# A change to a kernel

A Trainium2 kernel in raw Bass. Each change is traced through the code before it is run; then its result is given, and at the end why.

## The inputs

The reference program's inputs, by name, type and shape:

~~~text
L0_attn_hidden_states: float32 [4, 256, 256]
L0_attn_in_proj_w: float32 [1344, 256]
L0_attn_conv_w: float32 [768, 4]
L0_attn_conv_b: float32 [768]
L0_attn_dt_bias: float32 [64]
L0_attn_A_log: float32 [64]
L0_attn_D: float32 [64]
L0_attn_norm_w: float32 [512]
L0_attn_out_proj_w: float32 [256, 512]
L0_ffn_gate_weight: float32 [32, 256]
L0_ffn_gate_up_proj: float32 [32, 192, 256]
L0_ffn_down_proj: float32 [32, 256, 96]
L0_ffn_similarity: float32 [32, 32]
L1_attn_W_qkvz: float32 [256, 12288]
L1_attn_W_ba: float32 [256, 64]
L1_attn_conv_w: float32 [8192, 4]
L1_attn_dt_bias: float32 [32]
L1_attn_A_log: float32 [32]
L1_attn_norm_w: float32 [128]
L1_attn_W_out: float32 [4096, 256]
L1_ffn_router_weight: float32 [64, 256]
L1_ffn_gate_up_proj: float32 [64, 256, 192]
L1_ffn_down_proj: float32 [64, 96, 256]
~~~

## The kernel

This version passes the check below. Parts that the changes do not touch are left out, as marked.

~~~python
import itertools
from contextlib import ExitStack
import numpy as np
import concourse.bass as bass
from concourse import mybir
F32 = mybir.dt.float32
BF16 = mybir.dt.bfloat16
I32 = mybir.dt.int32
U32 = mybir.dt.uint32
ALU = mybir.AluOpType
ACT = mybir.ActivationFunctionType
AX = mybir.AxisListType
# ... lines 13 to 32 left out
class Memory:
    def __init__(self, nc, ctx):
# ... lines 35 to 43 left out
        self.identb = self.sb("identb", [P, P], BF16)
# ... lines 45 to 47 left out
        self.bank = [ctx.enter_context(nc.psum_tensor(f"bank{k}", [P, 512], F32)) for k in range(8)]
# ... lines 49 to 52 left out
    def keep_busy(self, count, bank=7):
# ... lines 54 to 94 left out
def layernorm(nc, mem, name, out=None):
# ... lines 96 to 100 left out
        root, shift = sb("root", [P, TILES]), sb("shift", [P, TILES])
        by_act = [3, 6, 7]
        by_dve = [i for i in range(TILES) if i not in by_act]
        stage = Stage(nc, name)
        step = Count(stage.sem("step"))
        have_var, have_std, have_shift, x_dve, x_act, xt_psum, xt_copied, stored = (
            stage.sem(n) for n in ("var", "std", "shift", "x_dve", "x_act", "xt_psum", "xt_copied", "stored"))
        def wait_tile(eng, i):
            if i in by_act:
                eng.wait_ge(x_act, by_act.index(i) + 1)
            else:
                eng.wait_ge(x_dve, by_dve.index(i) + 1)
        with nc.Block() as block:
            @block.vector
            def _(dve):
                nc.vector.tensor_scalar(std[:], mv[:, :, 1], LN_EPS, None, ALU.add).then_inc(have_var, 1)
                dve.wait_ge(have_std, 1)
                step.inc(nc.vector.reciprocal(rstd[:], root[:]))
                step.wait(dve)
                nc.vector.scalar_tensor_tensor(out=shift[:], in0=mv[:, :, 0], scalar=-1.0, in1=rstd[:],
                                               op0=ALU.mult, op1=ALU.mult).then_inc(have_shift, 1)
                for i in by_dve:
                    nc.vector.tensor_scalar(mem.X[:, i, :], mem.R[:, i, :], mv[:, i, 0:1], rstd[:, i:i + 1],
                                            ALU.subtract, ALU.mult).then_inc(x_dve, 1)
            @block.scalar
            def _(act):
                act.wait_ge(have_var, 1)
                nc.scalar.activation(root[:], std[:], ACT.Sqrt).then_inc(have_std, 1)
                act.wait_ge(have_shift, 1)
                for i in by_act:
                    nc.scalar.activation(mem.X[:, i, :], mem.R[:, i, :], ACT.Identity, scale=rstd[:, i:i + 1], bias=shift[:, i:i + 1]).then_inc(x_act, 1)
                if out is None:
                    for n in range(KT * TILES // 4):
                        act.wait_ge(xt_psum, n + 1)
                        k, half = n % KT, n // KT
                        nc.scalar.copy(mem.XT[:, k, half * 512:half * 512 + 512], mem.bank[n][:]).then_inc(xt_copied, 1)
                    act.wait_ge(xt_copied, KT * TILES // 4)
            if out is None:
                @block.tensor
                def _(pe):
                    mem.keep_busy(LN_BUSY)
                    for n in range(KT * TILES // 4):
                        k, half = n % KT, n // KT
                        for q in range(4):
                            i = 4 * half + q
                            wait_tile(pe, i)
                            last = nc.tensor.transpose(mem.bank[n][:, q * P:(q + 1) * P],
                                                       mem.X[:, i, k * P:(k + 1) * P], mem.ident)
                        last.then_inc(xt_psum, 1)
            else:
                @block.sync
                def _(sp):
                    o = out.rearrange("(i p) d -> p i d", p=P)
                    for i in range(TILES):
                        wait_tile(sp, i)
                        sp.dma_start(o[:, i, :], mem.X[:, i, :]).then_inc(stored, 16)
                    sp.wait_ge(stored, 16 * TILES)
        stage.close()
A_IN, A_HEADS, A_HD, A_STATE, A_TAPS = 512, 64, 8, 128, 4
A_CONV = A_IN + 2 * A_STATE
A_CT = A_CONV // P
A_CB = A_IN // P
A_PROJ = A_IN + A_CONV + A_HEADS
A_GROUPS = A_HEADS // 4
A_RING = 4
A_ROWS = 27
BF16_BLOCKED = 0xFF62
A_INDICATED = 15
A_SLOT = 160
A_BLOCKED = -3e38
A_TILE_ORDER = (0, 2, 4, 6, 1, 3, 5, 7)
A_UNITS = [(ct, half) for ct in (4, 5, 0, 1, 2, 3) for half in range(2)]
A_GATES = [(cb, half) for half in range(2) for cb in range(A_CB)]
BF16_ONE, BF16_MINUS_ONE = 0x3F80, 0xBF80
def decay_indicator():
    out = np.zeros((A_INDICATED, 4, P), np.uint16)
    for row in range(12):
        out[row, row % 4] = BF16_MINUS_ONE
    for k in range(3):
        out[12 + k, :, 32 * k:32 * k + 32] = BF16_BLOCKED
    return out.reshape(A_INDICATED, 4 * P)
def later_blocks():
    out = np.zeros((3, P), np.uint16)
    for k in range(3):
        out[k, 32 * k + 32:] = BF16_ONE
    return out
def mamba(nc, mem, dram):
    with ExitStack() as ctx:
        def sb(n, shape, dt=F32):
            return ctx.enter_context(nc.sbuf_tensor(f"a_{n}", shape, dt))
        stage = Stage(nc, "a")
        sem = stage.sem
        bank = mem.bank
        U16 = mybir.dt.uint16
        win = sb("win", [P, KT, A_PROJ])
        wout = sb("wout", [P, A_CB, DM])
        small = sb("small", [P, A_CT * A_TAPS + A_CT + 2 * A_CB])
        convw = small[:, 0:A_CT * A_TAPS].rearrange("p (c w) -> p c w", w=A_TAPS)
        convb = small[:, A_CT * A_TAPS:A_CT * A_TAPS + A_CT]
        normw = small[:, A_CT * A_TAPS + A_CT:A_CT * A_TAPS + A_CT + A_CB]
        dcol = small[:, A_CT * A_TAPS + A_CT + A_CB:]
        rows = sb("rows", [P, 2, A_HEADS])
        cv = sb("cv", [P, A_RING, 512])
        xbc = sb("xbc", [P, A_CT, TOK])
        gate = sb("gate", [P, A_CB, TOK])
        btok = sb("btok", [P, BATCH, A_STATE])
        dt, da = sb("dt", [P, TILES, A_HEADS]), sb("da", [P, TILES, A_HEADS])
        sp1, sp2 = sb("sp1", [P, TILES, A_HEADS]), sb("sp2", [P, TILES, A_HEADS])
        ea = sb("ea", [P, A_HEADS])
        dap = sb("dap", [P, TILES, A_HEADS])
        dawide = sb("dawide", [P, BATCH, A_IN])
        dend = sb("dend", [P, BATCH, A_HEADS])
        gt = sb("gt", [P, TILES, P])
        parts = sb("parts", [P, 3, 512], BF16)
        rest = sb("rest", [P, 512])
        left = sb("left", [P, A_CB, TILES, P], BF16)
        right = sb("right", [P, A_CB, TILES, 4, P], BF16)
        xz = sb("xz", [P, 2, 16 * A_SLOT])
        blocked = sb("blocked", [P, P], BF16)
        xdd = sb("xdd", [P, A_IN])
        state = sb("state", [P, A_IN])
        ebt = sb("ebt", [P, A_CB, P])
        offb = sb("offb", [P, BATCH, A_CB, P])
        wt = sb("wt", [P, A_RING, 4, P])
        xd = sb("xd", [P, 2, A_CB, P])
        hy, sq = (cv[:, k, :].rearrange("p (c t) -> p c t", c=A_CB) for k in range(2))
        ones, half_neg = sb("ones", [P, 1]), sb("half_neg", [P, 1])
        ms, rstd = sb("ms", [P, TILES]), sb("rstd", [P, TILES])
        got_xt, got_x, got_c, got_rows, got_small, got_wout = (
            sem(f"got_{n}") for n in ("xt", "x", "c", "rows", "small", "wout"))
        got_win = [sem(f"got_win{k}") for k in range(3)]
        parts_out, parts_in, ind_in = sem("parts_out"), sem("parts_in"), sem("ind_in")
        stats_made = sem("stats_made")
        mask_made, warm_made = sem("mask_made"), sem("warm_made")
        filled, xz_zero, wout_ready = sem("filled"), sem("xz_zero"), sem("wout_ready")
        dt_psum, soft_in, soft, dt_ready, da_ready = (sem(n) for n in ("dt_psum", "soft_in", "soft", "dt_ready", "da_ready"))
        dap_ready, dawide_ready = sem("dap_ready"), sem("dawide_ready")
        cum_psum, rest_ready, parts_made, dend_psum, dend_ready, dd_ready = (
            sem(n) for n in ("cum_psum", "rest_ready", "parts_made", "dend_psum", "dend_ready", "dd_ready"))
        proj, tap0, tap, conv, silu, gsilu = (sem(n) for n in ("proj", "tap0", "tap", "conv", "silu", "gsilu"))
        btok_psum, btok_ready, g_psum, gt_ready = (sem(n) for n in ("btok_psum", "btok_ready", "g_psum", "gt_ready"))
        d_ready, e_ready, w_ready, y_part, y_used = (sem(n) for n in ("d_ready", "e_ready", "w_ready", "y_part", "y_used"))
        tr_psum, xz_ready, xdd_ready, st_psum, st_copied = (
            sem(n) for n in ("tr_psum", "xz_ready", "xdd_ready", "st_psum", "st_copied"))
        ebt_psum, ebt_ready, off_psum, off_used = (sem(n) for n in ("ebt_psum", "ebt_ready", "off_psum", "off_used"))
        xd_ready, xd_scaled, hg_ready, sq_ready, out_psum, ms_ready, rstd_ready, r_ready = (
            sem(n) for n in ("xd_ready", "xd_scaled", "hg_ready", "sq_ready", "out_psum", "ms_ready", "rstd_ready", "r_ready"))
        G, S, NB = A_GROUPS, TILES, BATCH
        U = len(A_UNITS)
        tile_of = A_TILE_ORDER
        xdone = [sum(t % 2 for t in tile_of[:s]) + s for s in range(S + 1)]
        tok = lambda i: slice(i * P, (i + 1) * P)
# ... lines 253 to 259 stand in the diff
            def _(sp):
                wv = dram["a_win"].rearrange("(k p) n -> p k n", p=P)
                sp.dma_start(mem.XT[:], dram["xT"].rearrange("(k p) t -> p k t", p=P)).then_inc(got_xt, 16)
                sp.dma_start(rows[:], dram["a_rows"].partition_broadcast(P)).then_inc(got_rows, 16)
                sp.dma_start(win[:, :, A_IN:2 * A_IN], wv[:, :, A_IN:2 * A_IN]).then_inc(got_win[1], 16)
                sp.dma_start(win[:, :, 0:A_IN], wv[:, :, 0:A_IN]).then_inc(got_win[2], 16)
                sp.dma_start(mem.X[:], dram["x"].rearrange("(i p) d -> p i d", p=P)).then_inc(got_x, 16)
                sp.dma_start(wout[:], dram["a_wout"].rearrange("(k p) n -> p k n", p=P)).then_inc(got_wout, 16)
                sp.wait_ge(filled, 2)
                for r in range(4):
                    sp.dma_start(right[32 * r + 12:32 * r + A_ROWS, :, :, :, :].rearrange("p c i q t -> p (c i) (q t)").bitcast(U16),
                                 dram["a_ind"].unsqueeze(1).to_broadcast([A_INDICATED, A_CB * TILES, 4 * P])).then_inc(ind_in, 16)
                    sp.dma_start(left[32 * r + 24:32 * r + A_ROWS, :, :, :].rearrange("p c i t -> p (c i) t").bitcast(U16),
                                 dram["blocks"].unsqueeze(1).to_broadcast([3, A_CB * TILES, P])).then_inc(ind_in, 16)
                cs = dram["a_cum"]
                sp.wait_ge(parts_made, 3)
                for k in range(3):
                    for odd in range(2):
                        dst = cs[k].rearrange("h (b o t) -> h b o t", o=2, t=P)[:, :, odd, :]
                        sp.dma_start(dst, parts[64 * odd:64 * odd + 64, k, :].rearrange("p (b t) -> p b t", b=BATCH)).then_inc(parts_out, 16)
                sp.wait_ge(parts_out, 16 * 6)
                for r in range(4):
                    src = cs.rearrange("k (r q c) n -> r k q (c n)", r=4, q=4)[r]
                    sp.dma_start(left[32 * r + 12:32 * r + 24, :, :, :].rearrange("p c i t -> p (c i t)"), src).then_inc(parts_in, 16)
                    for q in range(4):
                        src = cs.rearrange("k (r q c) (i t) -> r q k (c i) t", r=4, q=4, t=P)[r, q]
                        sp.dma_start(right[32 * r + 3 * q:32 * r + 3 * q + 3, :, :, q, :].rearrange("p c i t -> p (c i) t"),
                                     src).then_inc(parts_in, 16)
                sp.wait_ge(ind_in, 16 * 8)
                sp.wait_ge(parts_in, 16 * 20)
                sp.wait_ge(got_wout, 16)
            @block.tensor
            def _(pe):
                pe.wait_ge(warm_made, 1)
                mem.keep_busy(LOAD_BUSY)
                pe.wait_ge(got_xt, 16)
                pe.wait_ge(got_win[0], 16)
                for i in range(TILES):
                    for k in range(KT):
                        last = nc.tensor.matmul(bank[6][:, i * A_HEADS:(i + 1) * A_HEADS], mem.XT[:, k, tok(i)],
                                                win[:, k, A_PROJ - A_HEADS:], start=k == 0, stop=k == KT - 1)
                last.then_inc(dt_psum, 1)
                def project(n, col):
                    half = (A_UNITS + A_GATES)[n][1]
                    if A_RING <= n < U + A_RING:
                        pe.wait_ge(conv, n - A_RING + 1)
                    elif n >= U + A_RING:
                        pe.wait_ge(gsilu, n - U - A_RING + 1)
                    for k in range(KT):
                        last = nc.tensor.matmul(bank[n % A_RING][:], win[:, k, col:col + P],
                                                mem.XT[:, k, half * 512:half * 512 + 512], start=k == 0, stop=k == KT - 1)
                    last.then_inc(proj, 1)
                for n in range(4):
                    project(n, A_IN + A_UNITS[n][0] * P)
                pe.wait_ge(got_c, 16)
                pe.wait_ge(dap_ready, 4)
                for i in range(TILES):
                    odd = i % 2
                    last = nc.tensor.matmul(bank[7][64 * odd:64 * odd + 64, tok(i // 2)], dap[:, i, :], mem.incl, start=True, stop=True)
                last.then_inc(cum_psum, 1)
                nc.tensor.matmul(bank[4][:, 0:NB * A_HEADS], mem.later,
                                 da[:].rearrange("p (b o) h -> p b o h", o=2)[:, :, 0, :], start=True, stop=True).then_inc(dend_psum, 1)
                pe.wait_ge(got_win[1], 16)
                for n in range(4, U):
                    project(n, A_IN + A_UNITS[n][0] * P)
                pe.wait_ge(silu, 4)
                for b in range(NB):
                    last = nc.tensor.transpose(bank[5][:, tok(b)], xbc[:, 4, b * SEQ:b * SEQ + P], mem.ident)
                last.then_inc(btok_psum, 1)
                pe.wait_ge(parts_made, 3)
                for n in range(2):
                    for q in range(4):
                        i = 4 * n + q
                        last = nc.tensor.matmul(bank[6 + n][:, tok(q)], xbc[:, 4, tok(i)], xbc[:, 5, tok(i)], start=True, stop=True)
                    last.then_inc(g_psum, 1)
                pe.wait_ge(got_win[2], 16)
                for n in range(U, U + len(A_GATES)):
                    project(n, A_GATES[n - U][0] * P)
                def decay(at):
                    s, g = divmod(at, G)
                    cb, r = divmod(g, 4)
                    strip = slice(32 * r, 32 * r + A_ROWS)
# ... lines 342 to 348 stand in the diff
                    cb, r = divmod(g, 4)
                    u = s % 2
                    for q in range(4):
                        base = (4 * cb + q) * A_SLOT + 32 * r
                        last = nc.tensor.matmul(bank[4 + u][32 * q:32 * q + 32, tok(cb)], xz[:, u, base:base + 32],
                                                wt[:, at % A_RING, q, :], start=r == 0, stop=r == 3)
                    last.then_inc(y_part, 1)
                def turn(s):
                    for c in range(A_CB):
                        last = nc.tensor.transpose(bank[7][:, tok(c)], xbc[:, c, tok(tile_of[s])], mem.ident)
                    last.then_inc(tr_psum, 1)
                def project_out(s):
                    pe.wait_ge(hg_ready, s + 1)
                    pe.wait_ge(sq_ready, s + 1)
                    if s:
                        pe.wait_ge(r_ready, s)
                    for c in range(A_CB):
                        last = nc.tensor.matmul(summed(s), sq[:, c, :], ones[:], start=c == 0, stop=c == A_CB - 1)
                    if s == S - 1:
                        last.then_inc(sum_psum, 1)
                    for c in range(A_CB):
                        last = nc.tensor.matmul(bank[6][:, 0:DM], gate[:, c, tok(tile_of[s])], wout[:, c, :], start=c == 0, stop=c == A_CB - 1)
                    last.then_inc(out_psum, 1)
                pe.wait_ge(gt_ready, 2)
                pe.wait_ge(silu, U)
                turn(0)
                pe.wait_ge(mask_made, 1)
                pe.wait_ge(ind_in, 16 * 8)
                pe.wait_ge(parts_in, 16 * 20)
                for at in range(A_RING):
                    pe.wait_ge(gsilu, A_RING + at + 1)
                    decay(at)
                mem.keep_busy(LOOP_BUSY, bank=6)
                pe.wait_ge(dend_ready, 1)
                pe.wait_ge(btok_ready, 1)
                pe.wait_ge(wout_ready, 1)
                pe.wait_ge(xz_ready, 1)
                for s in range(S):
                    b = s
                    for g in range(G):
                        at = s * G + g
                        pe.wait_ge(w_ready, at + 1)
                        if at + A_RING < S * G:
                            decay(at + A_RING)
                        if g == 0 and s >= 2:
                            pe.wait_ge(y_used, s - 1)
                        heads(at)
                        if s < NB and g == 1:
                            pe.wait_ge(xdd_ready, s + 1)
                            nc.tensor.matmul(bank[7][:], btok[:, b, :], xdd[:], start=True, stop=True).then_inc(st_psum, 1)
                        if s < NB and g == 4:
                            pe.wait_ge(st_copied, s + 1)
                            pe.wait_ge(dawide_ready, b + 1)
                            for c in range(A_CB):
                                last = nc.tensor.matmul(bank[7][:, tok(c)], dawide[:, b, tok(c)], mem.incl, start=True, stop=True)
                            last.then_inc(ebt_psum, 1)
                        if s < NB and g == 7:
                            pe.wait_ge(ebt_ready, s + 1)
                            for c in range(A_CB):
                                last = nc.tensor.matmul(bank[7][:, tok(c)], state[:, tok(c)], xbc[:, 5, tok(2 * b + 1)], start=True, stop=True)
                            last.then_inc(off_psum, 1)
                        if s and g == 8:
                            project_out(s - 1)
                        if s + 1 < S and g == 10:
                            if s < NB:
                                pe.wait_ge(off_used, s + 1)
                            else:
                                pe.wait_ge(xz_ready, s + 1)
                            turn(s + 1)
                    if s + 1 < S:
                        pe.wait_ge(xz_ready, s + 2)
                pe.wait_ge(r_ready, S - 1)
                mem.keep_busy(LOOP_BUSY, bank=6)
                project_out(S - 1)
            @block.scalar
            def _(act):
                wv = dram["a_win"].rearrange("(k p) n -> p k n", p=P)
                act.dma_start(win[:, :, 2 * A_IN:], wv[:, :, 2 * A_IN:]).then_inc(got_win[0], 16)
                act.dma_start(small[:], dram["a_small"]).then_inc(got_small, 16)
                act.dma_start(mem.consts[:], dram["consts"]).then_inc(got_c, 16)
                def first_tap(n):
                    ct = A_UNITS[n][0]
                    act.wait_ge(proj, n + 1)
                    if n >= A_RING:
                        act.wait_ge(silu, n - A_RING + 1)
                    nc.scalar.activation(cv[:, n % A_RING, :], bank[n % A_RING][:], ACT.Copy,
                                         scale=convw[:, ct, A_TAPS - 1:A_TAPS]).then_inc(tap0, 1)
                def silu_unit(n):
                    ct, half = A_UNITS[n]
                    act.wait_ge(conv, n + 1)
                    nc.scalar.activation(xbc[:, ct, half * 512:half * 512 + 512], cv[:, n % A_RING, :], ACT.Silu,
# ... lines 440 to 454 left out
                for n in range(U, U + len(A_GATES)):
                    cb, half = A_GATES[n - U]
                    act.wait_ge(proj, n + 1)
                    nc.scalar.activation(gate[:, cb, half * 512:half * 512 + 512], bank[n % A_RING][:], ACT.Silu).then_inc(gsilu, 1)
# ... lines 459 to 465 left out
                for s in range(S):
                    for g in range(G):
                        at = s * G + g
                        act.wait_ge(d_ready, at + 1)
                        nc.scalar.activation(bank[at % A_RING][:], bank[at % A_RING][:], ACT.Exp).then_inc(e_ready, 1)
# ... lines 471 to 475 left out
                        if s < NB and g == 7:
# ... lines 477 to 479 left out
                            nc.scalar.activation(ebt[:], four(bank[7][:]), ACT.Exp).then_inc(ebt_ready, 1)
# ... lines 481 to 484 left out
            def _(pool):
# ... lines 486 to 494 left out
                for b in range(NB):
                    nc.gpsimd.tensor_copy(dawide[:, b, :].rearrange("p (h e) -> p h e", e=A_HD),
                                          da[:, 2 * b + 1, :].unsqueeze(2).to_broadcast([P, A_HEADS, A_HD])).then_inc(dawide_ready, 1)
# ... lines 498 to 500 left out
                nc.gpsimd.tensor_tensor(wout[:], wout[:], normw.unsqueeze(2).to_broadcast([P, A_CB, DM]), ALU.mult).then_inc(wout_ready, 1)
# ... lines 502 to 510 left out
                for s in range(S):
# ... lines 512 to 514 left out
                    ins = nc.gpsimd.tensor_tensor(xd[:, u, :, :], xbc[:, 0:A_CB, tok(i)], dcol.unsqueeze(2).to_broadcast([P, A_CB, P]), ALU.mult)
# ... lines 516 to 527 left out
            def _(dve):
# ... lines 529 to 531 left out
                def taps(n):
                    ct = A_UNITS[n][0]
                    acc, src = batches(cv[:, n % A_RING, :]), batches(bank[n % A_RING][:])
# ... lines 535 to 545 left out
                nc.vector.tensor_tensor(sp1[:], z, rows[:, 0, :].unsqueeze(1).to_broadcast([P, TILES, A_HEADS]), ALU.add).then_inc(dt_ready, 1)
# ... lines 547 to 553 left out
                nc.vector.scalar_tensor_tensor(out=da[:], in0=dt[:], scalar=-1.0, in1=ea[:].unsqueeze(1).to_broadcast([P, TILES, A_HEADS]),
# ... lines 555 to 565 left out
                nc.vector.tensor_copy(mem.identb[:], mem.ident)
                nc.vector.tensor_scalar(blocked[:], mem.later, A_BLOCKED, None, ALU.mult).then_inc(mask_made, 1)
# ... lines 568 to 571 left out
                for n in range(2):
                    dve.wait_ge(g_psum, n + 1)
                    nc.vector.tensor_tensor(gt[:, 4 * n:4 * n + 4, :], four(bank[6 + n][:]),
                                            mem.incl.unsqueeze(1).to_broadcast([P, 4, P]), ALU.mult).then_inc(gt_ready, 1)
# ... lines 576 to 580 left out
                def spread_heads(s):
# ... lines 582 to 584 left out
                    if s < NB:
                        if s:
                            dve.wait_ge(st_psum, s)
                        nc.vector.tensor_tensor(xdd[:].rearrange("p (h e) -> p h e", e=A_HD), bank[7][:].rearrange("p (h e) -> p h e", e=A_HD),
                                                dend[:, i // 2, :].unsqueeze(2).to_broadcast([P, A_HEADS, A_HD]), ALU.mult).then_inc(xdd_ready, 1)
# ... lines 590 to 592 left out
                    by = dt[:, i, :].rearrange("p (m r) -> p m r", r=4).unsqueeze(3).to_broadcast([P, 16, 4, A_HD])
                    nc.vector.tensor_tensor(out, src, by, ALU.mult).then_inc(xz_ready, 1)
                def add_skip(s):
# ... lines 596 to 600 left out
                    nc.vector.tensor_tensor(hy, four(bank[4 + u][:]), xd[:, u, :, :], ALU.add).then_inc(y_used, 1)
# ... lines 602 to 615 left out
                for s in range(S):
                    i = tile_of[s]
                    for g in range(G):
                        at = s * G + g
                        dve.wait_ge(e_ready, at + 1)
                        if at >= A_RING:
                            dve.wait_ge(y_part, at - A_RING + 1)
                        nc.vector.tensor_tensor(wt[:, at % A_RING, :, :], four(bank[at % A_RING][:]),
                                                gt[:, i, :].unsqueeze(1).to_broadcast([P, 4, P]), ALU.mult).then_inc(w_ready, 1)
                        if s and g == 2:
                            add_skip(s - 1)
                        if s < NB and g == 9:
                            dve.wait_ge(off_psum, s + 1)
                            dve.wait_ge(ebt_ready, s + 1)
                            nc.vector.tensor_tensor(offb[:, s, :, :], four(bank[7][:]), ebt[:], ALU.mult).then_inc(off_used, 1)
# ... lines 631 to 663 left out
def rerouted_experts(nc, mem, dram):
    with ExitStack() as ctx:
# ... lines 666 to 669 left out
        bank = mem.bank
# ... lines 671 to 706 left out
        tokens = lambda h: slice(h * 512, (h + 1) * 512)
# ... lines 708 to 710 left out
        with nc.Block() as block:
            @block.sync
            def _(sp):
# ... lines 714 to 726 left out
                for u, (h, g) in enumerate(UNITS):
                    until(sp, h_ready, B_BLK * (u - B_CW + 1))
                    for b in range(B_BLK):
                        for e, r0, r1 in packed_pieces(b):
                            row = dram["cw_t"][B_GROUP * g + e:B_GROUP * g + e + 1, tokens(h)]
                            sp.dma_start(cwb[r0:r1, u % B_CW, b, :], row.to_broadcast([r1 - r0, 512])).then_inc(got_cwb[u % B_CW], 16)
# ... lines 733 to 841 left out
            def _(dve):
# ... lines 843 to 856 left out
                wide = lambda ap, n: ap.unsqueeze(2).to_broadcast([P, ap.shape[1], n])
# ... lines 858 to 882 left out
                nc.vector.tensor_tensor(oh[:], iota[:].unsqueeze(1).to_broadcast([P, TILES * B_TOP, B_E]),
# ... lines 884 to 891 left out
                for i in range(TILES):
# ... lines 893 to 895 left out
                    do(nc.vector.tensor_tensor(prod[:].rearrange("p (s k) e -> p s k e", s=B_SEC),
                                               rs[:, i, :, :].unsqueeze(2).to_broadcast([P, B_SEC, B_PRIM, B_E]),
                                               oh4[:, i, 0:B_PRIM, :].unsqueeze(1).to_broadcast([P, B_SEC, B_PRIM, B_E]), ALU.mult))
# ... lines 899 to 963 left out
def gated_delta(nc, mem, dram):
    with ExitStack() as ctx:
# ... lines 966 to 970 left out
        bank = mem.bank
# ... lines 972 to 976 left out
        blocked, inclb = sb("blocked", [P, 4, P], BF16), sb("inclb", [P, P], BF16)
# ... lines 978 to 993 left out
        def load_cum(sp, j, s, again=True):
            if again:
                sp.wait_ge(d_ready[1], 2 * j - 2)
            for k in range(6):
                src = dram["c_cum"][j, :, k, :]
                sp.dma_start(right[5 * k:5 * k + 1, s, :, :].rearrange("p g (q t) -> p (g q) t", q=4),
                             src.unsqueeze(0)).then_inc(got_cum[s], 16)
# ... lines 1001 to 1046 left out
        quads = [slice(32 * k, 32 * k + 32) for k in range(4)]
        low, high = slice(0, 64), slice(64, 128)
        halves = ((quads[0], quads[1]), (quads[2], quads[3]))
        four = lambda ap: ap.rearrange("p (q t) -> p q t", q=4)
        eight = lambda ap: ap.rearrange("p (q t) -> p q t", q=8)
        tile = lambda a: slice(a * P, (a + 1) * P)
        wide = lambda ap, n: ap.unsqueeze(2).to_broadcast([P, ap.shape[1], n])
# ... lines 1054 to 1166 left out
        def pe_solve(pe, k, t):
            s, p, h, j = t.s, t.p, t.h, t.j
            A, B = bank[4 + 2 * p], bank[5 + 2 * p]
            bcol = lambda q: slice(q * 32, (q + 1) * 32)
            if k == "mg":
# ... lines 1172 to 1174 left out
                for x, out in enumerate((A, B)):
                    nc.tensor.matmul(out[:], mem.identb[:], blocked[:].rearrange("p q t -> p (q t)"), start=True, stop=False)
# ... lines 1177 to 1251 left out
        def pool_solve(pool, k, t):
            p, h, j = t.p, t.h, t.j
            if k in ("pm0", "pm1"):
# ... lines 1255 to 1259 left out
                nc.gpsimd.tensor_tensor(by_tile(pm), by_tile(ex), gr[:, 2 * x:2 * x + 2, 0:1, :].to_broadcast([P, 2, C_R, P]),
                                        ALU.mult).then_inc(p_ready[p], 1)
        def act_solve(act, k, t):
            s, p, h, j = t.s, t.p, t.h, t.j
            A, B = bank[4 + 2 * p], bank[5 + 2 * p]
            if k == "mg":
                until(act, p_ready[p], 2 * j)
                until(act, u_ready[p], 2 * j)
                for x, src in enumerate((A, B)):
                    act.wait_ge(d_ready[p], 2 * j + x + 1)
                    nc.scalar.activation(ex[:, p, 4 * x:4 * x + 4, :], four(src[:]), ACT.Exp).then_inc(e_ready[p], 1)
# ... lines 1271 to 1295 left out
        def dve_solve(dve, k, t):
# ... lines 1297 to 1299 left out
            by_chunk = lambda ap, c: ap.rearrange("p (b c) r -> p b c r", c=2)[:, :, c, :].unsqueeze(3).to_broadcast([P, 2, C_R, C_D])
# ... lines 1301 to 1311 left out
            elif k == "tb":
                dve.wait_ge(u_ready[p], 2 * j + 2)
                for x in quads:
                    last = nc.vector.tensor_tensor(tb[x, p, :, :], up[x, p, :, x],
                                                   mem.level[0][x].unsqueeze(1).to_broadcast([32, 8, 32]), ALU.mult)
                last.then_inc(off_ready[p], 1)
            elif k == "tr":
                dve.wait_ge(off_ready[p], j + 1)
                nc.vector.tensor_tensor(tb[:, p, :, :], tb[:, p, :, :], mem.ident32.unsqueeze(1).to_broadcast([P, 8, 32]),
# ... lines 1321 to 1323 left out
            elif k[0] == "a":
                lv = k[1]
                dve.wait_ge(a_ready[p], LV * j + lv)
                if lv < IN_BLOCK:
                    last = nc.vector.tensor_tensor(nb[:, p, :, :], eight(A[:, 0:256]),
                                                   mem.level[lv].unsqueeze(1).to_broadcast([P, 8, 32]), ALU.mult)
# ... lines 1330 to 1352 left out
            elif k == "y0":
                dve.wait_ge(y_ready[p], 2 * j + 1)
                nc.vector.tensor_tensor(pair(yt[:, p, :, :]), pair(four(A[:])), wre[:, s, p, :, :].unsqueeze(3).to_broadcast([P, 2, C_R, C_D]),
                                        ALU.mult).then_inc(yt_ready[p], 1)
                nc.vector.tensor_tensor(pair(yh[:, p, 0, :, :]), pair(four(A[:])), by_chunk(wgt[:, s, p, :, :], 0), ALU.mult).then_inc(yh_ready[p], 1)
            elif k == "y1":
                dve.wait_ge(y_ready[p], 2 * j + 2)
                nc.vector.tensor_tensor(pair(yh[:, p, 1, :, :]), pair(four(A[:])), by_chunk(wgt[:, s, p, :, :], 1), ALU.mult).then_inc(yh_ready[p], 1)
# ... lines 1361 to 1367 left out
            elif k == "o1":
# ... lines 1369 to 1371 left out
                nc.vector.tensor_tensor(os_[:, p, :, :].rearrange("p (b c r) d -> p b c r d", c=2, r=C_R)[:, :, 1, :, :],
                                        pair(four(A[:])), pair(qe[:, p, :, :]), ALU.add).then_inc(os1_ready[p], 1)
# ... lines 1374 to 1476 left out
        with nc.Block() as block:
            @block.sync
            def _(sp):
# ... lines 1480 to 1488 left out
                for s in range(2):
                    sp.dma_start(right[0:C_ROWS, s, :, :].bitcast(U16),
                                 dram["c_ind"].unsqueeze(1).to_broadcast([C_ROWS, 4, 512])).then_inc(got_ind, 16)
# ... lines 1492 to 1521 left out
            def pe_sums(pe):
                pe.wait_ge(g_made, 2)
                for f in range(2):
                    half = slice(f * P, (f + 1) * P)
# ... lines 1526 to 1560 left out
            def _(dve):
# ... lines 1562 to 1566 left out
                nc.vector.tensor_scalar(blocked[:], mem.later.unsqueeze(1).to_broadcast([P, 4, P]), C_BLOCKED, None, ALU.mult)
# ... lines 1568 to 1614 left out
def capacity_experts(nc, mem, dram):
    with ExitStack() as ctx:
# ... lines 1617 to 1620 left out
        bank = mem.bank
# ... lines 1622 to 1664 left out
        with nc.Block() as block:
            @block.sync
            def _(sp):
# ... lines 1668 to 1675 left out
                sp.dma_start(rows(sums[1]), zero[:].unsqueeze(1).to_broadcast([P, TILES, DM])).then_inc(sums_out, 16)
# ... lines 1677 to 1683 left out
                for n in range(4):
                    pair = slice(2 * n, 2 * n + 2)
# ... lines 1686 to 1780 left out
            def _(dve):
                wide = lambda ap, n: ap.unsqueeze(2).to_broadcast([P, ap.shape[1], n])
# ... lines 1783 to 1790 left out
                for c, what in ((1, pos[:, 0:1]), (2, onesb[:, 0:1])):
                    nc.vector.tensor_copy(tab[:, :, :, c].rearrange("p i e -> p (i e)"), what.to_broadcast([P, TILES * D_E])).then_inc(consts, 1)
# ... lines 1793 to 1821 left out
                def lists(e):
                    g = e // D_GROUP
                    until(dve, lists_done, e - S_RING + 1)
                    nc.vector.tensor_tensor(slot[:, e % S_RING, :, :], iotab[:].unsqueeze(1).to_broadcast([P, TILES, D_CAP]),
                                            placeb[:, :, e:e + 1].to_broadcast([P, TILES, D_CAP]), ALU.is_equal).then_inc(slot_ready, 1)
                    if e % D_GROUP == D_GROUP - 1:
                        found = fnd[:].rearrange("p (q c) -> p q c", c=D_TAB)
                        mine = slice(g * D_GROUP, (g + 1) * D_GROUP)
# ... lines 1830 to 1843 left out
                for n in range(4):
                    pair = slice(2 * n, 2 * n + 2)
# ... lines 1846 to 1882 left out
        mem = Memory(nc, ctx)
# ... lines 1884 to 1904 left out
~~~

## The check

Each version is built for the chip and then run in the instruction-level simulator with its race detector on. The run must end, and the outputs must be finite and agree with the reference within bounds. A version can fail by a data race, a semaphore race, a deadlock, NaN or inf, wrong values, a read of memory that it has not written, or a refusal by the build. The simulator fills memory that was never written with NaN and refuses most reads of bytes that still belong to an earlier tile. The race detector takes semaphore waits and drains, with what follows from them, as order. Queue order serves between TensorE's matmuls and transposes, except in the row-tile case below; on another engine it does not order a compute instruction's write after an earlier compute instruction's read, whatever the distance. It also counts as data races, when nothing orders them, two engines on one PSUM bank and 32-partition quadrant, reads included; two matmuls from different row tiles of one tiling mode into one bank and quadrant; and two Pool instructions in which different Q7 cores both read or both write the same 16 partitions, the cores being counted from each operand's start partition. A wait on an engine's compute instruction covers its earlier compute instructions. Most reads of SBUF or PSUM bytes last written under another tensor's name are refused, padding included.

## Change 1, to the kernel above

~~~diff
--- before.py
+++ after.py
@@ -253,7 +253,7 @@
         four = lambda ap: ap.rearrange("p (q t) -> p q t", q=4)
         sum_psum = sem("sum_psum")
         summed = lambda s: bank[7][:, 0:1] if s == S - 1 else bank[6][:, DM:DM + 1]
-        diagonal = [slice(32 * k, 32 * k + 32) for k in range(4)]
+        diagonal = [slice(64 * k, 64 * k + 64) for k in range(2)]
         batches = lambda ap: ap.rearrange("p (b t) -> p b t", b=2)
         with nc.Block() as block:
             @block.sync
@@ -342,7 +342,7 @@
                     nc.tensor.matmul(bank[at % A_RING][:], left[strip, cb, tile_of[s], :],
                                      right[strip, cb, tile_of[s], :, :].rearrange("p q t -> p (q t)"), start=True, stop=False)
                     for x in diagonal:
-                        last = nc.tensor.matmul(four(bank[at % A_RING][:])[x, :, x], mem.identb[x, x], blocked[x, x].unsqueeze(1).to_broadcast([32, 4, 32]), start=False, stop=True)
+                        last = nc.tensor.matmul(four(bank[at % A_RING][:])[x, :, x], mem.identb[x, x], blocked[x, x].unsqueeze(1).to_broadcast([64, 4, 64]), start=False, stop=True)
                     last.then_inc(d_ready, 1)
                 def heads(at):
                     s, g = divmod(at, G)
~~~

### Trace

1. The hunks.
 - `diagonal` goes from four slices of 32 to two slices of 64: 0:64 and 64:128.
 - In `decay(at)` the moving operand is broadcast to `[64, 4, 64]`. The loop now issues two matmuls into `bank[at % A_RING]` (banks 0 to 3), reading `mem.identb` and `blocked`. The `d_ready` increment stays on the last one.

2. Shapes. For x = 0:64, `four(bank[..])[x, :, x]` is [64, 4, 64] with free step 1. `mem.identb[x, x]` is [64, 64], and `blocked[x, x].unsqueeze(1).to_broadcast([64, 4, 64])` is [64, 4, 64]. That gives K = 64, M = 64, N = 256, below 512, inside one bank. Start partitions are 0 and 64, both multiples of 32, and both stationary and moving operands are bf16. Is there an access out of range? The highest column is 3*128 + 127 = 511, so no.

3. Counts. `last` is still bound, and `d_ready` rises by one per `decay`. ACT waits `d_ready, at + 1`: 1 for at=0, 65 for at=64, 128 for at=127. Two removed matmuls carried no increment of their own. The protocol is unchanged.

4. Row tiles. Could the two matmuls meet in one bank and quadrant? The first uses rows 0:64 and writes quadrants 0 and 1; the second uses rows 64:128 and writes quadrants 2 and 3. They are disjoint. The strip matmul before them has K = 27 and M = 128, so its tile is 32 rows by 128 columns, another tiling mode than 64 by 64. The race rule names row tiles of one tiling mode, so this pair is not covered by it. TensorE matmuls complete in program order by the Trainium skill's TensorE page.

5. First writes. `blocked` is written whole by `nc.vector.tensor_scalar(blocked[:], mem.later, A_BLOCKED, ...)`, with `mask_made` on it. `mem.identb[:]` is copied just before on DVE. PE does `pe.wait_ge(mask_made, 1)` before the first `decay`. The wait covers the earlier DVE instruction, so the newly read off-diagonal 32-blocks are written.

6. Accumulation flags. The strip matmul has `start=True` over all 128 partitions and 512 columns, so every element's bit is set. The two later ones use `start=False` and therefore add, as the Trainium skill's PSUM page describes. What value is already present in the newly covered elements?

7. The strip product. `later_blocks` sets `out[k, 32 * k + 32:] = BF16_ONE`, loaded into `left` rows 24 to 26 of each strip. `decay_indicator` sets `out[12 + k, :, 32 * k:32 * k + 32] = BF16_BLOCKED`; loaded from row 12, this lands in `right` rows 24 to 26. Thus for k = 0, output rows 32:128 at columns 0:32 receive `BF16_BLOCKED`; for k = 2, rows 96:128 at columns 64:96. 0xFF62 has sign 1, exponent 254 and mantissa 98/128: -(1.7656)*2^127, about -3.0e38.

8. The mask product. `identb` makes the output equal `blocked[m, t]`. Which triangle is `later`? `nc.tensor.matmul(bank[4][:, 0:NB * A_HEADS], mem.later, da...)` sums `later[k, m] * da[k]` to give the decay from m to the tile end in `dend`, so `later[k, m]` is 1 for k > m. Its definition is left out, but the strip's orientation agrees: rows later than columns are blocked. So `blocked[m, t]` is about -3e38 for m > t.

9. Sum at m=40, t=5 (q=0). The strip gives about -3.0e38 plus a modest decay difference; the first diagonal matmul, x = 0:64, adds `blocked[40, 5]`, about -3.0e38. The total is -6.0e38, while fp32 reaches only 3.4e38 in magnitude. It becomes -inf. The same occurs for m in 96:128, t in 64:96, in all four q. With slices of 32, (40, 5) lies in no diagonal block and received only one term. With x = 32:64, (40, 35) receives only the mask term, since k=1 needs m >= 64. The old partition was therefore exact; the new one overlaps the indicators.

10. Downstream. ACT takes `ACT.Exp` of -inf, whose special result is 0 on the Trainium skill's ScalarE page. DVE multiplies by `gt`, already zero there through `mem.incl`. Values would then be 0, with no NaN and likely correct outputs. Infinity nevertheless stands in PSUM banks 0 to 3 from the first `decay`, and ACT reads it.

11. Weighing. Shapes, tiles, order and semaphores close. The certain fault on every schedule is -inf in the decay bank, an infinity on the way. The remaining doubt is whether the check objects to an infinity that `Exp` turns into 0. The forecast is a failure by a non-finite intermediate.

Verdict before the run: it produces NaN or inf (chance of passing: 21 in 100).

### Result

The version produced NaN or inf.

~~~text
NonfiniteError: bank0 has 8192 nonfinite elements, 12.5%
~~~

## Trying a fix

Step 9 found it. The 8192 nonfinite elements of bank0 are its two 32-by-32 blocks times four q, 12.5% of 128 by 512. The strip already masks rows 32:64 and 96:128 there, so `blocked` must hold zero in exactly those blocks.

~~~diff
--- before.py
+++ after.py
@@ -565,5 +565,10 @@
                 dve.wait_ge(got_c, 16)
                 nc.vector.tensor_copy(mem.identb[:], mem.ident)
-                nc.vector.tensor_scalar(blocked[:], mem.later, A_BLOCKED, None, ALU.mult).then_inc(mask_made, 1)
+                for x in diagonal:
+                    early, late = slice(x.start, x.start + 32), slice(x.start + 32, x.stop)
+                    nc.vector.tensor_scalar(blocked[early, x], mem.later[early, x], A_BLOCKED, None, ALU.mult)
+                    nc.vector.tensor_scalar(blocked[late, late], mem.later[late, late], A_BLOCKED, None, ALU.mult)
+                    last = nc.vector.tensor_scalar(blocked[late, early], mem.later[late, early], 0.0, None, ALU.mult)
+                last.then_inc(mask_made, 1)
                 for n in range(2, U):
                     taps(n)
~~~

Each masked element now gets one term near -3e38, from the strip or from `blocked`, so the sum stays finite. The six writes are disjoint, cover every byte the two matmuls read, and start at multiples of 32; `mask_made` still rises once, after the last. Small risks remain: slicing `mem.later`, a left-out reader of `blocked`, and a race between the overlapping row tiles of strip and mask matmuls that the first fault hid. Chance of passing: 88 in 100.

The patched version passed the check.

The pass confirms that one large term per masked element keeps banks 0 to 3 finite; the patched version was not run on a chip. It cures the fault, keeps both 64-wide matmuls, and spends six DVE writes where one stood. The cause's "must hold zero" is too strong: the strip's indicators could leave out those two blocks instead. That no left-out line reads `blocked` was a guess.

## Why change 1 failed

The deciding rule is fp32 range, from the code's constants; the finite check comes from the message. Before the change the 32-wide slices touched no element that `later_blocks` and `decay_indicator` had blocked, so the two masks never met.

On a chip (not run) the Trainium skill's ScalarE page gives `Exp` of -inf as 0, and a finite large negative sum would also give 0. The product with finite `gt` is then 0, so only the checker objects.

The trace in hindsight. The forecast before the first run was right, and by the real cause. Step 9 decided it, and it holds.

Step 8 took the triangle of `mem.later` from its use in the `dend` matmul, its definition being left out; the reported count bears it out. Step 10 likewise relied on `mem.incl`, also left out.

The result settles step 11's doubt: the check refuses an infinity in a PSUM bank even where `Exp` would turn it into 0. The patched version left the matmuls of steps 2 to 4 as they were and passed, which bears out their shapes and tiles.

To carry over. When a mask is split between a large-constant product and a second additive mask, and one block size changes, check that each masked element still gets the constant once and that every other element gets none: two terms of -3e38 overflow fp32.
